# A change to a kernel

A Trainium2 kernel in Tile. Each change is traced through the code before it is run; then its result is given, and at the end why.

## The inputs

From the reference program:

~~~python
kernel_name = 'mk_perceiver_d2_seqx_r8_276f8c'
~~~

The reference program's inputs, by name, type and shape:

~~~text
x: float32 [8, 64, 512]
ctx_4096: float32 [8, 1601, 512]
L0_xattn_Wq: float32 [512, 4096]
L0_xattn_bq: float32 [4096]
L0_xattn_Wkv: float32 [512, 2048]
L0_xattn_bkv: float32 [2048]
L0_xattn_Wo: float32 [4096, 512]
L0_xattn_bo: float32 [512]
L0_attn_W_in: float32 [2048, 512]
L0_attn_conv_w: float32 [1024, 4]
L0_attn_conv_b: float32 [1024]
L0_attn_W_x: float32 [64, 1024]
L0_attn_W_dt: float32 [1024, 32]
L0_attn_b_dt: float32 [1024]
L0_attn_A_log: float32 [1024, 16]
L0_attn_D: float32 [1024]
L0_attn_W_out: float32 [512, 1024]
L0_ffn_weight: float32 [512, 512]
L0_ffn_bias: float32 [512]
L1_attn_wq: float32 [512, 512]
L1_attn_wk: float32 [512, 512]
L1_attn_wv: float32 [512, 512]
L1_attn_wo: float32 [512, 512]
L1_ffn_w_gate: float32 [8, 170, 64]
L1_ffn_w_up: float32 [8, 170, 64]
L1_ffn_w_down: float32 [8, 64, 170]
~~~

## The kernel

This version passes the check below. Parts that the changes do not touch are left out, as marked.

~~~python
from contextlib import ExitStack
import concourse.bass as bass
import concourse.tile as tile
from concourse import mybir
from concourse.masks import make_identity
from concourse._compat import with_exitstack
FP = mybir.dt.float32
FR = mybir.dt.float32r
AF = mybir.ActivationFunctionType
ALU = mybir.AluOpType
AX = mybir.AxisListType
PSUM = bass.MemoryType.PSUM
DRAM = bass.MemoryType.DRAM
P = 128
D = 512
NC = 4
T = 64
LK = 1601
LP = 1602
NKV = 8
G = 4
NT = 13
TAIL = LK - 12 * P
BLK = [(0, 384), (384, 384), (768, 384), (1152, 450)]
LB = 3
DIN = 1024
NCH = 8
NST = 16
HO = 1360
H8 = 170
NDN = 11
ISC = 128.0 ** -0.5
LAST_STAGE = 6
PINNED = ("vector", "scalar", "gpsimd")
WOB = 3
KVB, OB, MB = 4, 1, 1
VB, SB = 16, 11
VPLAN = ((), (0,), (1, 2), (3,), (4, 5), (6,), (7,), (8,), (9, 10), (11,), (12,), ())
KPLAN = (1, 2, None, 3, None, 0)
CPLAN = (0, 1, 2, None, None, 3)
AVPLAN = ((), (), (0, 1, 2, 3), (4, 5, 6, 7), (8, 9, 10, 11), (12,))
EXPLAN = ((0,), (1, 2), (3,), (4, 5), (6,), ())
BUFS = {"a2": 5, "lv": 3, "bc": 1, "xpad": 1, "b2": 5, "b4": 2, "w2": 3, "xr": 2}
BUFS_TAIL = {"a2": 6, "du": 2, "bc": 2, "xpad": 4, "s4": 11, "kb": 3, "b2": 8, "b4": 3, "w2": 12, "xr": 2}
def rows_of(t):
    return TAIL if t == 12 else P
class Late:
    def __init__(self, kernel, eng):
        self.kernel, self.tc, self.eng = kernel, kernel.tc, eng
    def __getattr__(self, name):
        f = getattr(self.eng, name)
        if not self.kernel.pinning:
            return f
        return lambda *a, **k: self.tc.keep_in_program_order(f(*a, **k))
class Side:
    def __init__(self, kernel, engines):
        self.nc = kernel.tc.nc
        self.late = {e: Late(kernel, getattr(self.nc, e)) for e in engines}
    def __getattr__(self, name):
        return self.late.get(name) or getattr(self.nc, name)
class Kernel:
    def __init__(self, ctx, tc, ins, out):
        self.ctx, self.tc, self.nc = ctx, tc, tc.nc
        self.i = ins
        self.out = out
        self.B = ins["x"].shape[0] // T
        self.n = 0
        self.pinning = True
        self.flush = False
    def nm(self, s):
        self.n += 1
        return f"{s}_{self.n}"
    def sb(self, tag, shape, dt=FP, bufs=None, pool=None):
        if pool is None:
            pool, bufs = self.ca if tag in MAMBA_TAGS else self.cp, bufs or self.bufs.get(tag)
            if tag in REST and self.tp and not self.tail:
                pool, bufs, tag = self.tp, REST[tag], tag + "_r"
        return pool.tile(shape, dt, name=self.nm(tag), tag=tag, bufs=bufs)
    def split(self, hi, lo, src, bias=None, eng=None):
        nc = self.nc
        eng = eng or nc.vector
        if bias is None:
            nc.scalar.copy(hi, src)
            eng.tensor_tensor(lo, src, hi.bitcast(FP), ALU.subtract)
        else:
            nc.scalar.activation(hi, src, AF.Identity, bias=bias)
            eng.scalar_tensor_tensor(lo, src, bias, hi.bitcast(FP), ALU.add, ALU.subtract)
    def rsqrt(self, out, v, eps, scale, pool, shape, big=None):
        nc = self.nc
        big = shape[1] > 1 if big is None else big
        w = self.sb("a2" if big else "rsq_w", shape, pool=None if big else pool)
        t = self.sb("a2" if big else "rsq_t", shape, pool=None if big else pool)
        eps = eps[: shape[0]]
        nc.scalar.activation(w, v, AF.Ln, bias=eps, scale=scale)
        nc.scalar.activation(w, w, AF.Exp, scale=-0.5)
        if big:
            nc.vector.tensor_scalar(t, v, scale, eps, ALU.mult, ALU.add)
            nc.vector.tensor_tensor(t, t, w, ALU.mult)
        else:
            nc.vector.scalar_tensor_tensor(t, v, eps, w, ALU.add, ALU.mult)
        nc.vector.scalar_tensor_tensor(t, t, -0.5, w, ALU.mult, ALU.mult)
        nc.vector.scalar_tensor_tensor(out, t, 1.5, w, ALU.add, ALU.mult)
    def recip(self, out, w):
        nc = self.nc
        nc.scalar.activation(out, w, AF.Ln)
        nc.scalar.activation(out, out, AF.Exp, scale=-1.0)
        nc.vector.tensor_tensor(w, w, out, ALU.mult)
        nc.vector.scalar_tensor_tensor(out, w, 2.0, out, ALU.subtract, ALU.mult, reverse0=True)
    def layernorm(self, out, x, n, pool):
        nc = self.nc
        st = self.sb("ln_st", [P, 6], pool=pool)
        mv = self.sb("ln_mv", [P, 2], pool=pool)
        rs = self.sb("ln_rs", [P, 1], pool=pool)
        nc.vector.bn_stats(st[:n], x)
        nc.vector.bn_aggr(mv[:n], st[:n])
        self.rsqrt(rs[:n], mv[:n, 1:2], self.eps5, 1.0, pool, [n, 1])
        nc.vector.tensor_scalar(out, x, mv[:n, 0:1], rs[:n], ALU.subtract, ALU.mult)
    def consts(self):
        nc, i = self.nc, self.i
        c = self.ctx.enter_context(self.tc.tile_pool(name="const", bufs=1))
        self.c = c
        self.ident = c.tile([P, P], FP, name="ident")
        make_identity(nc, self.ident)
        self.eps5 = c.tile([P, 1], FP, name="eps5")
        nc.gpsimd.memset(self.eps5, 1e-5)
        self.ones = c.tile([P, P], FP, name="ones")
        nc.gpsimd.memset(self.ones, 1.0)
        self.eps6 = c.tile([P, 1], FP, name="eps6")
        nc.gpsimd.memset(self.eps6, 1e-6)
        def ld(name, shape):
            t = c.tile(shape, FP, name="c_" + name)
            nc.sync.dma_start(out=t, in_=i[name])
            return t
        self.bq = ld("bq", [P, 32])
        self.bk = ld("bk", [P, NKV])
        self.bv = ld("bv", [P, NKV])
    def consts2(self):
        nc, i = self.nc, self.i
        c = self.c
        def ld(name, shape):
            t = c.tile(shape, FP, name="c_" + name)
            nc.sync.dma_start(out=t, in_=i[name])
            return t
        self.cw = ld("conv_w", [P, NCH, 4])
        self.cb = ld("conv_b", [P, NCH])
        self.bdt = ld("b_dt", [P, NCH])
        self.A = ld("A_log", [P, NCH, NST])
        self.Dp = ld("Dp", [P, NCH])
# ... lines 149 to 157 left out
    def scratch(self):
        d = self.ctx.enter_context(self.tc.tile_pool(name="scr", bufs=1, space=DRAM))
        self.d = d
        def t(name, shape):
            return d.tile(shape, FP, name="d_" + name)
        B = self.B
# ... lines 164 to 172 left out
        self.dn_s = [t(f"dn{c}", [P, D]) for c in range(NDN)]
        self.bc_s = [t(f"bc{g}", [32, P]) for g in range(B // 2)]
    def q_ln(self, p):
        nc, i = self.nc, self.i
        self.qp = p
        NQ = self.B * T
        self.qT = p.tile([P, 2, NC, NQ], FR, name="q_lnT", bufs=1)
# ... lines 180 to 203 left out
    def q_split(self, src, w, h=None):
        nc, p = self.nc, self.qp
        t = self.sb("q_w", [P, NC, w], pool=p, bufs=2)
        nc.sync.dma_start(out=t, in_=src)
        h = h or self.sb("q_wh", [P, 2, NC, w], FR, pool=p, bufs=2)
        self.split(h[:, 0], h[:, 1], t)
        return h
    def q_head(self, kv):
        nc, i, p = self.nc, self.i, self.qp
        NQ = self.B * T
        first = kv == 0
        wk = self.sb("wk", [P, 2, NC, P], FR, pool=self.xp, bufs=1) if first else None
        wk = self.q_split(i["Wk"][kv], P, wk)
# ... lines 217 to 245 left out
                wv = self.sb("wv", [P, 2, NC, 256], FR, pool=self.xp, bufs=1) if first else None
# ... lines 247 to 250 left out
    def x_ctx(self, b, k):
        nc = self.nc
        o, w = BLK[k]
        if k == LB:
            t = self.sb("cxt", [P, 2, NC, BLK[LB][1]], FR, pool=self.xp, bufs=1)
        else:
            t = self.sb("cxb", [P, 2, NC, BLK[0][1]], FR, pool=self.xp, bufs=3)
        for c in range(NC):
            st = self.sb("cst", [P, BLK[LB][1]], pool=self.xp, bufs=3)
            nc.sync.dma_start(out=st[:, :w], in_=self.i["ctxT"][b, c, :, o : o + w])
            self.split(t[:, 0, c, :], t[:, 1, c, :], st[:, :w], eng=nc.gpsimd)
        self.ctxb[(b, k)] = t
    def cblk(self, b, k):
        if (b, k) not in self.ctxb:
            self.x_ctx(b, k)
        return self.ctxb[(b, k)]
    def at(self, t):
        blk = min(t // 3, LB)
        return blk, (t - 3 * blk) * P
    def x_v(self, b, j, t):
        nc = self.nc
        if j not in self.wv_t:
            w = self.sb("wv", [P, 2, NC, 256], FR, pool=self.xp, bufs=1)
# ... lines 274 to 276 left out
        ps = self.px.tile([P, D], FP, name=self.nm("v_ps"), tag="kv", bufs=KVB)[:, :256]
# ... lines 278 to 288 left out
    def x_w(self, b, i):
        if (b, i) == (0, 0):
            self.wkt[(b, i)] = self.kpre[0]
            return
        w = self.sb("wk", [P, 2, NC, P], FR, pool=self.xp, bufs=1)
        self.nc.sync.dma_start(out=w.bitcast(FP), in_=self.wk_s[i])
        self.wkt[(b, i)] = w
    def x_q(self, b, i):
        q = self.sb("q", [P, 2, 256], FR, pool=self.xp, bufs=2)
        self.nc.sync.dma_start(out=q.bitcast(FP), in_=self.q_s[i][b].rearrange("p l g t -> p l (g t)"))
        self.q[(b, i)] = q
    def x_k(self, b, i, blk, w):
# ... lines 301 to 303 left out
        ps = self.px.tile([P, D], FP, name=self.nm("k_ps"), tag="kv", bufs=KVB)
# ... lines 305 to 312 left out
    def x_s(self, b, i, st):
        nc = self.nc
        q = self.q[(b, i)]
        S = self.S.setdefault((b, i), [])
# ... lines 317 to 319 left out
        for g in [(2 * st, 2 * st + 1)] + ([(12,)] if st == 5 else []):
            sp = self.px.tile([P, 2, 256], FP, name=self.nm("s_ps"), tag="kv", bufs=KVB)
# ... lines 322 to 338 left out
    def x_max(self, b, i):
        nc = self.nc
        m = self.mf.pop((b, i))
        ps = self.px.tile([P, 2, 256], FP, name=self.nm("m_ps"), tag="m", bufs=MB)
        for h in range(2):
            nc.tensor.transpose(ps[:, 0, h * P : (h + 1) * P], m[:, 0, h * P : (h + 1) * P], self.ident)
        col = self.sb("mc", [P, 2], pool=self.xp, bufs=2)
        nc.vector.tensor_reduce(col, ps[:, 0].rearrange("p (h k) -> p h k", k=P), AX.X, ALU.max, negate=True)
        self.mm[(b, i)] = (ps, col)
    def x_spread(self, b, i):
        ps, col = self.mm[(b, i)]
        for h in range(2):
            self.nc.tensor.matmul(
                ps[:, 1, h * P : (h + 1) * P], lhsT=col[:, h : h + 1].to_broadcast([P, P]), rhs=self.ident, start=True, stop=True
            )
    def x_exp(self, b, i, n):
        nc = self.nc
        ps = self.mm[(b, i)][0]
        S = self.S[(b, i)]
# ... lines 358 to 388 left out
    def x_av(self, b, i, ts):
        nc = self.nc
        if ts[0] == 0:
            self.o[(b, i)] = self.px.tile([P, 2, 256], FP, name=self.nm("o_ps"), tag="o", bufs=OB)
        ps = self.o[(b, i)]
        j, hc = i // 2, (i % 2) * P
        S = self.S[(b, i)]
        for t in ts:
            r = rows_of(t)
            nc.tensor.matmul(ps[:, 0], lhsT=self.v[(b, j, t)][:r, hc : hc + P], rhs=S[t // 2][:r, t % 2], start=t == 0, stop=t == NT - 1)
# ... lines 399 to 415 left out
            ot = self.sb("ot", [P, 1, G, 2, T], pool=self.xp, bufs=OTB)
            nc.scalar.activation(ot[:, 0, :, odd], oav, AF.Identity, bias=self.bv[:, i : i + 1])
        else:
            ot = self.sb("ot", [P, 2, G, 2, T], FR, pool=self.xp, bufs=OTB)
# ... lines 420 to 425 left out
    def x_wo(self, b, i):
        nc = self.nc
        if i == 0:
            x = self.xw.tile([P, D], FP, name=self.nm("x1"), tag="x1")
# ... lines 430 to 435 left out
        ot = self.ot.pop((b, i))
        ps = self.px.tile([P, D], FP, name=self.nm("w_ps"), tag="kv", bufs=KVB)
# ... lines 438 to 463 left out
        def k(u, blk):
            if u and (*u, blk) not in self.kt:
                self.kt[(*u, blk)] = self.x_k(*u, blk, self.wkt[u])
                return 2.13
            return 0
# ... lines 469 to 522 left out
    def total(self, src, tag):
        nc = self.nc
        n = src.shape[1]
        ps = self.acc()
        nc.tensor.matmul(ps[:, :n], lhsT=self.ones, rhs=src, start=True, stop=True)
        t = self.sb(tag, [P, n])
        nc.vector.tensor_copy(t, ps[:, :n])
        return t
    def prep(self):
        nc, i = self.nc, self.i
        self.consts2()
        def hilo(src, dst):
            w = self.sb("b2", [P, D])
            nc.sync.dma_start(out=w, in_=src)
            t = self.sb("b4", [P, 2, D], FR)
            self.split(t[:, 0], t[:, 1], w, eng=nc.gpsimd)
            nc.sync.dma_start(out=dst, in_=t.bitcast(FP))
# ... lines 540 to 544 left out
        for c in range(NC):
            w = self.sb("b2", [P, D])
            nc.sync.dma_start(out=w, in_=i["ffnT"][c])
            pos = self.sb("b2", [P, D])
            nc.vector.tensor_scalar(pos, w, 0.5, None, ALU.is_gt)
            nt = self.sb("b2", [P, D])
            nc.vector.scalar_tensor_tensor(nt, w, -0.5, pos, ALU.is_lt, ALU.subtract)
            t = self.sb("b4", [P, 2, D], FR)
            nc.scalar.activation(t[:, 0], nt, AF.Copy, scale=-1.0)
            nc.sync.dma_start(out=self.ffn_s[c], in_=t[:, 0].bitcast(FP))
            m = self.sb("b2", [P, D])
            nc.vector.tensor_tensor(m, t[:, 0].bitcast(FP), w, ALU.mult)
            nc.vector.tensor_reduce(acc[:, 0, c : c + 1], m, AX.X, ALU.add)
# ... lines 558 to 562 left out
        self.s_ffn = self.c.tile([P, 1], FP, name="s_ffn")
# ... lines 564 to 576 left out
        for m, name in enumerate(("w_gate", "w_up", "w_down")):
            for hf in range(2):
                w = self.sb("b2", [P, D])
                nc.sync.dma_start(out=w[:, :340], in_=i[name][:, hf * 340 : (hf + 1) * 340])
                r = self.sb("po_r", [P, 2])
# ... lines 582 to 586 left out
        self.oct = self.c.tile([P, 3], FP, name="s_oct")
        self.othr = self.c.tile([P, 2, 3], FP, name="s_othr")
# ... lines 589 to 593 left out
        def tern(m, src, sgn, dst, w, ko):
            wt = self.sb("b2", [P, D])
            nc.sync.dma_start(out=wt[:, :w], in_=src)
            pos = self.sb("b2", [P, D])
            nc.vector.tensor_scalar(pos[:, :w], wt[:, :w], self.othr[:, 0, m : m + 1], None, ALU.is_gt)
            nc.vector.scalar_tensor_tensor(pos[:, :w], wt[:, :w], self.othr[:, 1, m : m + 1], pos[:, :w], ALU.is_lt, ALU.subtract)
            t = self.sb("b2", [P, D], FR)
            o = ko[1]
            nk = w // o
# ... lines 603 to 618 left out
        for k in range(NKV):
            for g in range(G):
                hilo(i["Wo"][k * G + g], self.wo_s[k][:, g])
                yield 1.5
    def lnT(self, x, n, hl=True, tg="b2"):
        ln = self.sb(tg, [P, D])
        self.layernorm(ln, x, P, self.cp)
        return self.trT(ln, n, hl, tg)
    def trT(self, ln, n, hl=True, tg="b2"):
        nc = self.nc
        tp = self.acc().rearrange("p (c t) -> p c t", t=P)
        for c in range(NC):
            nc.tensor.transpose(tp[:, c, :], ln[:, c * P : (c + 1) * P], self.ident)
        if hl:
            r = self.sb("b4", [P, 2, NC, P], FR)
            self.split(r[:, 0], r[:, 1], tp)
            return lambda c, a: r[:, a, c, :]
        r = self.sb(tg, [P, NC, P], FP)
        nc.scalar.copy(r, tp)
        return lambda c, a: r[:, c, :]
    def acc(self):
        return self.pc.tile([P, D], FP, name=self.nm("acc"), tag="acc", bufs=self.accb)
    def silu(self, x, e, r):
        nc = self.nc
        nc.scalar.activation(e, x, AF.Exp, scale=-1.0)
        nc.vector.tensor_scalar(e, e, 1.0, 1e38, ALU.add, ALU.min)
        self.recip(r, e)
        nc.vector.tensor_tensor(x, x, r, ALU.mult)
    def lin(self, lt, wts, N=D, exact=False, tg="w2"):
        ps = self.acc()[:, :N]
        for c, w in enumerate(wts):
            self.mm3(ps, lambda a: lt(c, a), w, N, c == 0, c == len(wts) - 1, exact, tg)
        return ps
    def mm32(self, ps, x, wt, start, stop):
        w = self.sb("w2", [P, D])
        self.nc.sync.dma_start(out=w, in_=wt)
        self.nc.tensor.matmul(ps, lhsT=x, rhs=w, start=start, stop=stop)
    def mm3(self, ps, lhsT, wt, N, start, stop, exact=False, tg="w2"):
        nc = self.nc
        if exact:
# ... lines 659 to 672 left out
    def chain(self, gi, bs):
# ... lines 674 to 677 left out
        def ffn(x, xo):
            fb = self.sb("b2", [P, D])
            nc.sync.dma_start(out=fb, in_=i["ffn_b"])
            nc.gpsimd.tensor_tensor(fb, fb, x, ALU.add)
            ps = self.lin(self.lnT(x, n), self.ffn_s, exact=True)
            yield 6
            nc.vector.scalar_tensor_tensor(xo, ps, self.s_ffn, fb, ALU.mult, ALU.add)
            yield 3
# ... lines 686 to 688 left out
            lambda x, xo: self.xattn1(bs, x, xo),
            self.attn1,
            self.ffn1,
        ]
        for f in blocks[: LAST_STAGE - 1]:
            xo = self.sb("xr", [P, D])
            yield from f(x, xo)
            x = xo
        nc.sync.dma_start(out=self.out[r0 : r0 + n, :], in_=x)
    def mamba(self, gi, x, xo):
        nc, i = self.nc, self.i
        tail = self.tail
        lt = self.lnT(x, P, hl=False, tg="a2")
        u = self.sb(self.tv, [P, NCH, 2, T])
        gs = 2 if tail else 4
        def proj(m):
            w = self.sb(self.tw, [P, NC, P])
            nc.sync.dma_start(out=w, in_=i["W_inT"][m])
            ps = self.acc()
            for k in range(NC):
                nc.tensor.matmul(ps[:, :P], lhsT=w[:, k, :], rhs=lt(k, 0), start=k == 0, stop=k == NC - 1)
            return ps[:, :P].rearrange("p (b t) -> p b t", t=T)
        def gate(c, z):
            nc.scalar.copy(z[:, c % 4], proj(NCH + c))
            if c % gs == gs - 1:
                self.silu(z[:, c % 4 - gs + 1 : c % 4 + 1], self.sb("a2", [P, gs, 2, T]), self.sb("a2", [P, gs, 2, T]))
        for c in range(NCH):
            psv = proj(c)
            xp = self.sb("xpad", [P, 2, T + 3])
            nc.gpsimd.memset(xp[:, :, 0:3], 0.0)
            nc.scalar.copy(xp[:, :, 3:], psv)
            uc = u[:, c]
            nc.scalar.activation(uc, xp[:, :, 0:T], AF.Identity, bias=self.cb[:, c : c + 1], scale=self.cw[:, c, 0:1])
            if not tail:
                yield 1
            for t in range(1, 4):
                nc.vector.scalar_tensor_tensor(uc, xp[:, :, t : t + T], self.cw[:, c, t : t + 1], uc, ALU.mult, ALU.add)
            yield 2 if tail else 1
            if c % gs == gs - 1:
                self.silu(u[:, c - gs + 1 : c + 1], self.sb("a2", [P, gs, 2, T]), self.sb("a2", [P, gs, 2, T]))
                yield gs
        wx = self.sb(self.tw, [P, NCH, 64])
        nc.sync.dma_start(out=wx, in_=i["W_xT"])
        ps = self.acc()
        for c in range(NCH):
            nc.tensor.matmul(ps[:64, :P], lhsT=wx[:, c, :], rhs=u[:, c].rearrange("p b t -> p (b t)"), start=c == 0, stop=c == NCH - 1)
        sm = self.sb("sm", [64, P], bufs=1)
        nc.scalar.copy(sm, ps[:64, :P])
        sq = self.sb("a2", [64, P])
        nc.vector.tensor_tensor(sq, sm, sm, ALU.mult)
        ps2 = self.acc()
        nc.tensor.matmul(ps2[:64, :P], lhsT=self.rblk, rhs=sq, start=True, stop=True)
        rs = self.sb("a2", [64, P])
        self.rsqrt(rs, ps2[:64, :P], self.eps6, self.rmean, self.cp, [64, P])
        nc.vector.tensor_tensor(sm, sm, rs, ALU.mult)
        nc.sync.dma_start(out=self.bc_s[gi], in_=sm[32:64])
        yield 3
        if tail:
            z = self.sb(self.tv, [P, NCH, 2, T])
            for c in range(NCH):
                gate(c, z[:, c // 4 * 4 : c // 4 * 4 + 4])
                yield 1.5
        dt = self.sb(self.tv, [P, NCH, 2, T])
        for h in range(2):
            ps = self.acc()
            wdt = self.sb(self.tw, [32, D])
            nc.sync.dma_start(out=wdt, in_=i["W_dtT"][:, h * D : (h + 1) * D])
            for c in range(4):
                cs = slice(c * P, (c + 1) * P)
                nc.tensor.matmul(ps[:, cs], lhsT=wdt[:, cs], rhs=sm[:32], start=True, stop=True)
            for c in range(4):
                k = 4 * h + c
                nc.scalar.activation(dt[:, k], ps[:, c * P : (c + 1) * P].rearrange("p (b t) -> p b t", t=T), AF.Identity, bias=self.bdt[:, k : k + 1])
                if c % gs == gs - 1:
                    self.softplus(dt[:, k - gs + 1 : k + 1], [P, gs, 2, T], nc.vector if tail and k < SPV else nc.gpsimd)
                    yield gs * 2
        HS = self.hs
        nh = NST // HS
        dus = None if tail else self.sb(self.tv, [P, NCH, 2, T])
        def bcast(sh):
            bc = self.sb("bc", [P, 2, HS, 2, T])
            for a in range(2):
                r = a * NST + sh * HS
                nc.sync.dma_start(
                    out=bc[:, a].rearrange("p s b t -> p (s b t)"),
                    in_=self.bc_s[gi][r : r + HS].rearrange("r t -> (r t)")[None, :].to_broadcast([P, HS * P]),
                )
            return bc
        def scan(c, sh, bc):
            da = self.sb(self.td, [P, HS, 2, T])
            for s in range(HS):
                k = sh * HS + s
                nc.scalar.activation(da[:, s], dt[:, c], AF.Exp, scale=self.A[:, c, k : k + 1])
            nc.gpsimd.memset(da[:, :, :, 0:1], 0.0)
            du = dus[:, c]
            if sh == 0:
                nc.gpsimd.tensor_tensor(du, dt[:, c], u[:, c], ALU.mult)
            h = self.sb(self.ts, [P, HS, 2, T])
            nc.gpsimd.tensor_tensor(h, bc[:, 0], du[:, None].to_broadcast([P, HS, 2, T]), ALU.mult)
            yield 1
            hf, df = h.rearrange("p s b t -> p (s b t)"), da.rearrange("p s b t -> p (s b t)")
            nc.vector.tensor_tensor_scan(hf, df, hf, 0.0, ALU.mult, ALU.add)
            yield 1
            (nc.gpsimd if c % 2 else nc.vector).tensor_tensor(h, h, bc[:, 1], ALU.mult)
            yield 1
            y = da[:, 0]
            nc.vector.tensor_reduce(y.rearrange("p b t -> p (b t)"), h.rearrange("p s b t -> p (b t) s"), AX.X, ALU.add)
            nc.vector.scalar_tensor_tensor(u[:, c], u[:, c], self.Dp[:, c : c + 1] if sh == 0 else 1.0, y, ALU.mult, ALU.add)
            yield 1
        wps = None
        if tail:
            CS = 4
            bcs = [bcast(sh) for sh in range(nh)]
            das = [self.acc().rearrange("p (s b t) -> p s b t", s=CS, b=2) for _ in range(2)]
            for da in das:
                nc.scalar.activation(da[:, :, :, 0:1], self.ident[:, : 2 * CS].rearrange("p (s b o) -> p s b o", s=CS, o=1), AF.Copy, scale=0.0)
            hp = self.acc()
            yp = [self.acc() for _ in range(2)]
            wps = self.acc()
            def finish(c):
                uc = u[:, c]
                y = yp[c % 2][:, :P].rearrange("p (b t) -> p b t", t=T)
                nc.vector.scalar_tensor_tensor(uc, uc, self.Dp[:, c : c + 1], y, ALU.mult, ALU.add)
                nc.gpsimd.tensor_tensor(uc, uc, z[:, c], ALU.mult)
                self.mamba_out(c, uc, wps)
            for c in range(NCH):
                du = self.sb("du", [P, 2, T])
                nc.gpsimd.tensor_tensor(du, dt[:, c], u[:, c], ALU.mult)
                for k0 in range(0, NST, CS):
                    da = das[k0 // CS % 2]
                    for s in range(CS):
                        nc.scalar.activation(da[:, s, :, 1:], dt[:, c, :, 1:], AF.Exp, scale=self.A[:, c, k0 + s : k0 + s + 1])
                    bc, o = bcs[k0 // HS], k0 % HS
                    if o == 0:
                        h8 = self.sb(self.ts, [P, HS, 2, T])
                    h = h8[:, o : o + CS]
                    hf = h.rearrange("p s b t -> p (s b t)")
                    (nc.vector if c < HV else nc.gpsimd).tensor_tensor(h, bc[:, 0, o : o + CS], du[:, None].to_broadcast([P, CS, 2, T]), ALU.mult)
                    eng, hs = (nc.gpsimd, hf) if k0 == CS else (nc.vector, hp)
                    nc.vector.tensor_tensor_scan(hs, da.rearrange("p s b t -> p (s b t)"), hf, 0.0, ALU.mult, ALU.add)
                    eng.tensor_tensor(hf, hs, bc[:, 1, o : o + CS].rearrange("p s b t -> p (s b t)"), ALU.mult)
                    for s in range(CS):
                        nc.tensor.matmul(
                            yp[c % 2][:, :P], lhsT=self.ident, rhs=h[:, s].rearrange("p b t -> p (b t)"), start=k0 + s == 0, stop=k0 + s == NST - 1
                        )
                    if c and k0 == CS:
                        finish(c - 1)
                    yield 15 / 4
            finish(NCH - 1)
        else:
            for sh in range(nh):
                bc = bcast(sh)
                for c in range(NCH):
                    yield from scan(c, sh, bc)
            wps = self.acc()
            for c in range(NCH):
                if c % 4 == 0:
                    z = self.sb("a2", [P, 4, 2, T])
                gate(c, z)
                yield 0.8
                if c % 4 == 3:
                    uc = u[:, c - 3 : c + 1]
                    nc.vector.tensor_tensor(uc, uc, z, ALU.mult)
                    for k in range(c - 3, c + 1):
                        self.mamba_out(k, u[:, k], wps)
                        yield 1
        nc.vector.tensor_tensor(xo, wps, x, ALU.add)
    def mamba_out(self, c, uc, ps):
        yt = self.sb("a2", [P, 2, P], FR)
        self.split(yt[:, 0, :], yt[:, 1, :], uc.rearrange("p b t -> p (b t)"))
        self.mm3(ps, lambda a: yt[:, a, :], self.wout_s[c], D, c == 0, c == NCH - 1, tg=self.t4)
    def softplus(self, x, shape, eng):
        nc = self.nc
        z = self.sb("a2", shape)
        w = self.sb("a2", shape)
        l = self.sb("a2", shape)
        q = self.sb("a2", shape) if self.tail else w
        nc.scalar.activation(z, x, AF.Abs)
        nc.scalar.activation(z, z, AF.Exp, scale=-1.0)
        nc.vector.tensor_scalar(w, z, 1.0, None, ALU.add)
        nc.scalar.activation(l, w, AF.Ln)
        nc.vector.scalar_tensor_tensor(w, w, -1.0, z, ALU.add, ALU.subtract)
        nc.vector.tensor_tensor(l, l, w, ALU.subtract)
        eng.tensor_scalar(q, z, 1.0 / 3.0, -0.5, ALU.mult, ALU.add)
        eng.tensor_tensor(q, q, z, ALU.mult)
        eng.tensor_scalar(q, q, 1.0, None, ALU.add)
        eng.tensor_tensor(q, q, z, ALU.mult)
        nc.vector.tensor_tensor(q, q, l, ALU.subtract)
        nc.vector.scalar_tensor_tensor(q, z, 2e-3, q, ALU.is_lt, ALU.mult)
        nc.vector.tensor_tensor(l, l, q, ALU.add)
        nc.vector.scalar_tensor_tensor(x, x, 0.0, l, ALU.max, ALU.add)
    def xattn1(self, bs, x, xo):
        nc, i = self.nc, self.i
        lt = self.lnT(x, P, hl=False)
        GW = [(0, (256, 256)), (1, (256, 256)), (2, (192, 192)), (2, (194,))]
        SW = [512, 512, 577]
        TS = ((0, 4), (4, 8), (8, NT))
        def scores(k, b):
            q0 = k * T
            if self.tail:
                s = self.sb("bc", [T, LP])
                S = [s[:, :512], s[:, 512:1024], s[:, 1024:]]
            else:
                S = [self.sb("b2", [T, 512]), self.sb("b2", [T, 512]), self.sb("b2", [T, 578])]
            o = 0
            for m, ws in GW:
                ps = self.acc()
                e = 0
                for w in ws:
                    cx = self.sb(self.tc4, [P, NC, 256])
                    nc.sync.dma_start(out=cx[:, :, :w], in_=i["ctxT"][b, :, :, o + e : o + e + w].rearrange("c p k -> p c k"))
                    for c in range(2):
# ... lines 901 to 909 left out
                    if self.tail:
                        yield 2
                lo = self.sb("b2", [T, D])
                nc.scalar.copy(lo[:, :e], ps[T:, :e])
                so = o - 512 * m
# ... lines 915 to 923 left out
            for m in range(3):
                nc.scalar.activation(S[m][:, : SW[m]], S[m][:, : SW[m]], AF.Exp, bias=nm[:, 3:4], accum_out=sm2[:, m : m + 1])
            sm = sm2[:, 3:4]
            nc.vector.tensor_reduce(sm, sm2[:, 0:3], AX.X, ALU.add)
            nc.vector.reciprocal(sm, sm)
            yield 3
            return S, sm
        def values(k, b, S, sm):
            q0 = k * T
            pts = []
            for m, (t0, t1) in enumerate(TS):
                pt = self.sb("b2", [P, 5, T])
                tp = self.acc().rearrange("p (t q) -> p t q", q=T)
                for t in range(t0, t1):
# ... lines 938 to 946 left out
            for t in range(0, NT, 2):
                two = t + 1 < NT
                r = rows_of(t)
                cx = self.sb(self.tc4, [P, 2, D])
                if two:
                    nc.sync.dma_start(out=cx, in_=i["ctxN"][b, t * P : (t + 2) * P, :].rearrange("(u p) d -> p u d", p=P))
# ... lines 953 to 961 left out
            if not self.tail:
                yield NT
            ta = self.sb("b2", [T, D])
            nc.scalar.copy(ta, ps[T:])
            nc.vector.tensor_tensor(ta, ps[:T], ta, ALU.add)
            if q0 == 0:
                nc.vector.scalar_tensor_tensor(xo[:T], ta, sm, x[:T], ALU.mult, ALU.add)
            else:
                tb = self.sb("b2", [P, D])
                nc.scalar.activation(tb[q0 : q0 + T], ta, AF.Copy, scale=sm)
                nc.vector.tensor_tensor(xo[q0 : q0 + T], tb[q0 : q0 + T], x[q0 : q0 + T], ALU.add)
            yield 2
# ... lines 974 to 979 left out
        else:
            for k, b in enumerate(bs):
                S, sm = yield from scores(k, b)
                yield from values(k, b, S, sm)
    def attn1(self, x, xo):
        nc = self.nc
# ... lines 986 to 988 left out
        def proj(m):
            if not tail:
                return self.lin(lt, self.wat_s[m], tg=self.t4)
            ps = self.acc()
            for c in range(NC):
                self.mm32(ps, lt(c, 0), w32[m, c], c == 0, c == NC - 1)
            return ps
        tr = []
        for m in (1, 0):
            ps = proj(m)
            t1 = self.sb("b2", [P, D])
            nc.scalar.activation(t1, ps, AF.Copy, scale=self.rot[:, 0:1])
            r = self.sb("b2", [P, D])
            psv = ps.rearrange("p (d two) -> p d two", two=2)
            tv = t1.rearrange("p (d two) -> p d two", two=2)
            rv = r.rearrange("p (d two) -> p d two", two=2)
            nc.vector.scalar_tensor_tensor(rv[:, :, 0], psv[:, :, 1], self.rot[:, 1:2], tv[:, :, 0], ALU.mult, ALU.add)
            nc.vector.scalar_tensor_tensor(rv[:, :, 1], psv[:, :, 0], self.rot[:, 2:3], tv[:, :, 1], ALU.mult, ALU.add)
            tp = self.acc().rearrange("p (c t) -> p c t", t=P)
            for c in range(NC):
                nc.tensor.transpose(tp[:, c, :], r[:, c * P : (c + 1) * P], self.ident)
            t = self.sb(self.tl, [P, NC, P])
            nc.scalar.copy(t, tp)
            tr.append(t)
            yield 4
        kT, qT = tr
        ps = proj(2)
        vb = self.sb("b4", [P, 16, 2, 32])
        nc.gpsimd.memset(vb, 0.0)
        for h2 in range(2):
# ... lines 1019 to 1023 left out
        yield 4
        ot = self.sb("b4", [P, 1, NC, P]) if tail else self.sb("b4", [P, 2, NC, P], FR)
        def scores(c):
            sp = self.acc()
            spv = sp.rearrange("p (h t) -> p h t", t=T)
            if self.tail:
                nc.tensor.matmul(spv, lhsT=self.ident, rhs=self.causal[:, None, :].to_broadcast([P, 8, T]), start=True, stop=False)
            kbs = [self.sb(self.tk, [P, 8, T]) for _ in range(2)]
            for k, kb in enumerate(kbs):
                (nc.vector if self.tail and c == 0 and k else nc.gpsimd).tensor_tensor(
                    kb, kT[:, c, k * T : (k + 1) * T][:, None, :].to_broadcast([P, 8, T]), self.hmask[:, :, None].to_broadcast([P, 8, T]), ALU.mult
                )
            for k, kb in enumerate(kbs):
# ... lines 1037 to 1042 left out
                )
            s = self.sb("b2", [P, 8, T])
            m = self.sb("a1m", [P, 8], bufs=4)
            if self.tail:
# ... lines 1047 to 1057 left out
        def values(c, s):
            tp = self.acc().rearrange("p (k q) -> p k q", q=P)
            sf = s.rearrange("p h t -> p (h t)")
            for k in range(NC):
                nc.tensor.transpose(tp[:, k, :], sf[:, k * P : (k + 1) * P], self.ident)
            pT = self.sb("b2", [P, NC, P])
            nc.scalar.copy(pT, tp)
            op = self.acc()
# ... lines 1066 to 1073 left out
        def wo(c):
            if tail:
                self.mm32(ps, ot[:, 0, c], w32[3, c], c == 0, c == NC - 1)
            else:
                self.mm3(ps, lambda a: ot[:, a, c], self.wat_s[3][c], D, c == 0, c == NC - 1, tg=self.t4)
        ahead = self.ahead
        ss = []
# ... lines 1081 to 1097 left out
    def ffn1(self, x, xo):
# ... lines 1099 to 1102 left out
        def lins(o, w):
# ... lines 1104 to 1112 left out
            for m in range(2):
                ps = pss[m] if self.tail else self.lin(lt, [g[:, m, o : o + w] for g in self.gu_s], N=w, exact=True)
                t = self.sb("b2", [P, D])
                nc.scalar.activation(t[:, :w], ps, AF.Copy, scale=self.oct[:, m : m + 1])
                gu.append(t)
                yield 2
            gus[o] = gu
        def act(o, w):
            e = self.sb("b2", [P, D])
            h = gus[o][0]
            self.silu(h[:, :w], e[:, :w], self.sb("b2", [P, D])[:, :w])
            nc.vector.tensor_tensor(h[:, :w], h[:, :w], gus[o][1][:, :w], ALU.mult)
            yield 3
        def down(o, w):
            h = gus[o][0]
            nk = (w + P - 1) // P
            if w % P:
                nc.gpsimd.memset(h[:, w : nk * P], 0.0)
            tp = self.acc().rearrange("p (c t) -> p c t", t=P)
            for c in range(nk):
                nc.tensor.transpose(tp[:, c, :], h[:, c * P : (c + 1) * P], self.ident)
            ht = self.sb("b4", [P, 2, NC, P], FR)
            self.split(ht[:, 0, :nk], ht[:, 1, :nk], tp[:, :nk])
            for c in range(nk):
                cc = o // P + c
                self.mm3(dn, lambda a: ht[:, a, c, :], self.dn_s[cc], D, cc == 0, cc == NDN - 1, True, self.tn)
            yield 4
        cols = ((0, 512), (512, 512), (1024, 336))
        steps = FFN_TAIL if self.tail else tuple((f, k) for k in range(3) for f in "lad")
        for f, k in steps:
            yield from {"l": lins, "a": act, "d": down}[f](*cols[k])
        nc.vector.scalar_tensor_tensor(xo, dn, self.oct[:, 2:3], x, ALU.mult, ALU.add)
    def setup(self, **env):
        self.__dict__.update(env)
    def run(self):
        nc, tc, ctx = self.nc, self.tc, self.ctx
        nc.scalar.preload_act_table_set("natural_log_exp_and_others")
        self.setup(bufs=BUFS, accb=2, hs=4, tail=False, ahead=1, **TAGS)
        self.pc = ctx.enter_context(tc.tile_pool(name="pc", bufs=2, space=PSUM))
        xctx = ctx.enter_context(ExitStack())
        self.px = xctx.enter_context(tc.tile_pool(name="px", bufs=2, space=PSUM))
        self.consts()
        self.scratch()
        self.xw = ctx.enter_context(tc.tile_pool(name="xw", bufs=2))
        self.xp = xctx.enter_context(tc.tile_pool(name="xp", bufs=2))
        qctx = ctx.enter_context(ExitStack())
        self.q_ln(qctx.enter_context(tc.tile_pool(name="qp", bufs=2, side="right")))
        B = self.B
        sizes = GROUPS.get(B) or [1] * B
        groups, k = [], 0
        for m in sizes:
            groups.append(list(range(k, k + m)))
            k += m
        self.place = {b: (k * T, len(g) * T) for g in groups for k, b in enumerate(g)}
        side, self.tp = [], None
        def start(gen, now, cost, end):
            env = {k: getattr(self, k) for k in ENV}
            if not self.tail:
                env["nc"] = Side(self, PINNED)
            side.append({"gen": gen, "cost": cost, "got": 0.0, "t0": now, "end": end, "env": env})
        def advance(now):
            base = {k: getattr(self, k, None) for k in ENV}
            for c in list(side):
                self.setup(**c["env"])
                goal = c["cost"] * min(1.0, (now - c["t0"]) / max(c["end"] - c["t0"], 1e-9))
                if now >= c["end"]:
                    goal = 1e9
                while c["got"] < goal:
                    try:
                        c["got"] += next(c["gen"])
                    except StopIteration:
                        if PRINT_COST:
                            print("side", c["got"])
                        side.remove(c)
                        break
            self.setup(**base)
        gi, now, xdone = 0, 0.0, 0.0
        for cost, fin in self.x_all(list(range(B))):
            xdone += cost
            if not self.flush:
                advance(xdone / X_COST)
            if fin == 0:
                qctx.close()
                self.cp = ctx.enter_context(tc.tile_pool(name="cp", bufs=2, side="right"))
                actx = ctx.enter_context(ExitStack())
                self.ca = actx.enter_context(tc.tile_pool(name="ca", bufs=2, side="right"))
                start(self.prep(), xdone / X_COST, PREP_COST, PREP_END)
            if fin is not None and gi < len(groups) and groups[gi][-1] == fin:
                g = groups[gi]
                now = xdone / X_COST
                last = gi == len(groups) - 1
                if last:
                    self.pinning = False
                    xctx.close()
                    actx.close()
                    self.pc = ctx.enter_context(tc.tile_pool(name="pt", bufs=3, space=PSUM))
                    self.ca = self.cp = self.tp = ctx.enter_context(tc.tile_pool(name="tp", bufs=2))
                    self.setup(bufs=BUFS_TAIL, accb=6, hs=8, tail=True, ahead=2, **TAGS_TAIL)
                start(self.chain(gi, g), now, CHAIN_COST, now + SPAN[gi])
                if last:
                    side.insert(0, side.pop())
                gi += 1
        while side:
            now += 0.01
            advance(now)
TAGS = {"tw": "a2", "ts": "a2", "td": "a2", "tc4": "b4", "tk": "b2", "t4": "w2", "tl": "b2", "tn": "w2", "tv": "lv"}
TAGS_TAIL = {"tw": "w2", "ts": "s4", "td": "s4", "tc4": "s4", "tk": "kb", "t4": "s4", "tl": "s4", "tn": "w2", "tv": "s4"}
ENV = ("nc", "cp", "ca", "pc", "bufs", "accb", "hs", "tail", "ahead", *TAGS)
GROUPS = {8: [2, 2, 2, 2], 2: [2]}
SPAN = [3.1,3.1,2.6,0.2]
PREP_END = 2.8
MAMBA_TAGS = ("a2", "lv", "bc", "xpad", "sm")
FFN_TAIL = (("l", 0), ("l", 1), ("a", 0), ("l", 2), ("a", 1), ("d", 0), ("a", 2), ("d", 1), ("d", 2))
REST = {"w2":8,"b4":3}
OTB = 1
SPV, HV = 2, 1
X_COST = 236.0
PREP_COST = 168.0
PRINT_COST = False
CHAIN_COST = 377.0
@with_exitstack
def perceiver_kernel(ctx: ExitStack, tc: tile.TileContext, ins, out: bass.AP):
    Kernel(ctx, tc, ins, out).run()
def _oct():
    import numpy as np
    triples = [(1, 2, 3), (1, 4, 5), (1, 7, 6), (2, 4, 6), (2, 5, 7), (3, 4, 7), (3, 6, 5)]
    J = np.zeros((8, 8), np.int64)
    S = np.zeros((8, 8), np.float32)
    def put(j, i, k, s):
        J[i, k], S[i, k] = j, s
    put(0, 0, 0, 1.0)
    for i in range(1, 8):
        put(0, i, i, 1.0)
        put(i, 0, i, 1.0)
        put(i, i, 0, -1.0)
    for a, b, c in triples:
        for x, y, z in ((a, b, c), (b, c, a), (c, a, b)):
            put(x, y, z, 1.0)
            put(y, x, z, -1.0)
    return J, S
def _layout(inp):
    import numpy as np
    f = np.float32
    B = inp["x"].shape[0]
    r = {}
    r["x"] = inp["x"].reshape(B * T, D)
    cx = inp["ctx_4096"]
    r["ctxN"] = cx
    ct = np.zeros((B, D, LP), f)
    ct[:, :, :LK] = np.transpose(cx, (0, 2, 1))
    r["ctxT"] = ct.reshape(B, NC, P, LP)
    r["Wq"] = inp["L0_xattn_Wq"].reshape(NC, P, NKV, D).transpose(2, 1, 0, 3)
    r["bq"] = inp["L0_xattn_bq"].reshape(32, P).T
    wkv = inp["L0_xattn_Wkv"].reshape(NC, P, 2 * NKV * P)
    r["Wk"] = wkv[:, :, : NKV * P].reshape(NC, P, NKV, P).transpose(2, 1, 0, 3)
    r["Wv"] = wkv[:, :, NKV * P :].reshape(NC, P, NKV // 2, 256).transpose(2, 1, 0, 3)
    r["bk"] = inp["L0_xattn_bkv"][: NKV * P].reshape(NKV, P).T
    r["bv"] = inp["L0_xattn_bkv"][NKV * P :].reshape(NKV, P).T
    r["Wo"] = inp["L0_xattn_Wo"].reshape(32, P, D)
    r["bo"] = np.broadcast_to(inp["L0_xattn_bo"][None], (P, D))
    r["W_inT"] = inp["L0_attn_W_in"].reshape(16, P, NC, P).transpose(0, 3, 2, 1)
    r["W_inN"] = inp["L0_attn_W_in"].T.reshape(NC, P, 2 * DIN)
    r["conv_w"] = inp["L0_attn_conv_w"].reshape(NCH, P, 4).transpose(1, 0, 2)
    r["conv_b"] = inp["L0_attn_conv_b"].reshape(NCH, P).T
    r["W_xT"] = inp["L0_attn_W_x"].reshape(64, NCH, P).transpose(2, 1, 0)
    r["W_dtT"] = inp["L0_attn_W_dt"].T
    r["b_dt"] = inp["L0_attn_b_dt"].reshape(NCH, P).T
    r["A_log"] = inp["L0_attn_A_log"].reshape(NCH, P, NST).transpose(1, 0, 2)
    r["Dp"] = inp["L0_attn_D"].reshape(NCH, P).T
    r["W_outT"] = inp["L0_attn_W_out"].T.reshape(NCH, P, D)
    r["ffnT"] = inp["L0_ffn_weight"].T.reshape(NC, P, D)
    r["ffn_b"] = np.broadcast_to(inp["L0_ffn_bias"][None], (P, D))
    r["attnT"] = np.stack([inp["L1_attn_" + w].T.reshape(NC, P, D) for w in ("wq", "wk", "wv", "wo")])
    J, S = _oct()
    for name, key in (("gateM", "w_gate"), ("upM", "w_up")):
        w = inp["L1_ffn_" + key][J]
        r[name] = w.transpose(0, 3, 1, 2).reshape(NC, P, HO)
        r[key] = inp["L1_ffn_" + key].reshape(P, 680)
    w = inp["L1_ffn_w_down"][J].transpose(0, 3, 1, 2).reshape(HO, D)
    dn = np.zeros((NDN * P, D), f)
    dn[:HO] = w
    r["downM"] = dn.reshape(NDN, P, D)
    r["w_down"] = inp["L1_ffn_w_down"].reshape(P, 680)
    rows = np.arange(D) // 64
    r["sgn_in"] = (-S[rows]).reshape(NC, P, 8).transpose(1, 0, 2)
    sd = np.zeros((NDN * P, 8), f)
    sd[:HO] = -S[np.arange(HO) // H8]
    r["sgn_dn"] = sd.reshape(NDN, P, 8).transpose(1, 0, 2)
    t = np.tile(np.arange(T, dtype=f), 2)
    r["rot"] = np.stack([np.cos(t), -np.sin(t), np.sin(t)], axis=1).astype(f)
    q = np.tile(np.arange(T), 2)[:, None]
    r["causal"] = np.where(np.arange(T)[None] <= q, 0.0, -1e30).astype(f)
    r["hmask"] = (np.arange(P)[:, None] // 16 == np.arange(8)[None]).astype(f)
    grp = np.array([0] * 32 + [1] * 16 + [2] * 16)
    r["rblk"] = (grp[:, None] == grp[None]).astype(f)
    r["rmean"] = (1.0 / np.array([32.0] * 32 + [16.0] * 32))[:, None].astype(f)
    return {k: np.ascontiguousarray(v) for k, v in r.items()}
def kernel(**inputs):
    import numpy as _np
    import concourse.bacc as _bacc
    import concourse.tile as _tile
    from concourse import mybir as _mybir
    from concourse.bass_utils import run_bass_kernel_spmd as _run
    nc = _bacc.Bacc("TRN2", target_bir_lowering=False, num_devices=1)
    arrays, ins = {}, {}
    for name, a in _layout({k: _np.asarray(v) for k, v in inputs.items()}).items():
        arrays[f"in_{name}_dram"] = a
        ins[name] = nc.dram_tensor(f"in_{name}_dram", a.shape, _mybir.dt.from_np(a.dtype), kind="ExternalInput").ap()
    B = inputs["x"].shape[0]
    out = nc.dram_tensor("out_0_dram", (B * T, D), _mybir.dt.from_np(_np.dtype("float32")), kind="ExternalOutput").ap()
    with _tile.TileContext(nc, schedule_with_timeline_sim=True) as tc:
        perceiver_kernel(tc, ins, out)
    r = _run(nc, [arrays], core_ids=[0])
    return r.results[0]["out_0_dram"].reshape(B, T, D)
~~~

## The check

Each version is built for the chip and then run in the instruction-level simulator with its race detector on. The run must end, and the outputs must be finite and agree with the reference within bounds. A version can fail by a data race, a semaphore race, a deadlock, NaN or inf, wrong values, a read of memory that it has not written, or a refusal by the build. The simulator fills memory that was never written with NaN and refuses most reads of bytes that still belong to an earlier tile. Tile gives a tile its slot at its first write; tiles of one tag take their slots in the order in which the code first writes them, while other ready work may be reordered; a deadlock over slots is found when the kernel is built.

## Change 1, to the kernel above

~~~diff
--- before.py
+++ after.py
@@ -40,7 +40,7 @@
 CPLAN = (0, 1, 2, None, None, 3)
 AVPLAN = ((), (), (0, 1, 2, 3), (4, 5, 6, 7), (8, 9, 10, 11), (12,))
 EXPLAN = ((0,), (1, 2), (3,), (4, 5), (6,), ())
-BUFS = {"a2": 5, "lv": 3, "bc": 1, "xpad": 1, "b2": 5, "b4": 2, "w2": 3, "xr": 2}
+BUFS = {"a2": 5, "y": 2, "lv": 3, "bc": 1, "xpad": 1, "b2": 5, "b4": 2, "w2": 3, "xr": 2}
 BUFS_TAIL = {"a2": 6, "du": 2, "bc": 2, "xpad": 4, "s4": 11, "kb": 3, "b2": 8, "b4": 3, "w2": 12, "xr": 2}
 def rows_of(t):
     return TAIL if t == 12 else P
@@ -791,7 +791,7 @@
             yield 1
             (nc.gpsimd if c % 2 else nc.vector).tensor_tensor(h, h, bc[:, 1], ALU.mult)
             yield 1
-            y = da[:, 0]
+            y = self.sb("y", [P, 2, T])
             nc.vector.tensor_reduce(y.rearrange("p b t -> p (b t)"), h.rearrange("p s b t -> p (b t) s"), AX.X, ALU.add)
             nc.vector.scalar_tensor_tensor(u[:, c], u[:, c], self.Dp[:, c : c + 1] if sh == 0 else 1.0, y, ALU.mult, ALU.add)
             yield 1
@@ -1221,7 +1221,7 @@
 GROUPS = {8: [2, 2, 2, 2], 2: [2]}
 SPAN = [3.1,3.1,2.6,0.2]
 PREP_END = 2.8
-MAMBA_TAGS = ("a2", "lv", "bc", "xpad", "sm")
+MAMBA_TAGS = ("a2", "y", "lv", "bc", "xpad", "sm")
 FFN_TAIL = (("l", 0), ("l", 1), ("a", 0), ("l", 2), ("a", 1), ("d", 0), ("a", 2), ("d", 1), ("d", 2))
 REST = {"w2":8,"b4":3}
 OTB = 1
~~~

### Trace

1. The diff, hunk by hunk.
- Hunk 1: `BUFS` gains `"y": 2`, two slots for a new SBUF tag; `BUFS_TAIL` is untouched.
- Hunk 2: in `scan`, `y` moves from the slice `da[:, 0]` (tag `a2`) to a new tile `self.sb("y", [P, 2, T])`, fp32.
- Hunk 3: `MAMBA_TAGS` gains `"y"`, which selects pool `ca`. No PSUM bank, engine or instruction count changes.

2. Pool and slot count. `sb` runs `pool, bufs = self.ca if tag in MAMBA_TAGS else self.cp, bufs or self.bufs.get(tag)`. For `"y"` this gives `ca` and 2. `REST` holds only `w2` and `b4`, so no redirection to `tp` happens.

3. Is `"y"` ever looked up in `BUFS_TAIL`? `scan` is called only in the `else:` of `if tail:`. Non-tail chains carry `bufs=BUFS` in their `env`. The tail's own `y` in `finish` is a local view of `yp`, in a different closure. The lookup never meets `BUFS_TAIL`.

4. Shapes. Old `da` is `[P, HS, 2, T]` with `hs=4`, so `da[:, 0]` is `[128, 2, 64]`. The new tile is `[128, 2, 64]`, 512 bytes per partition. `y.rearrange("p b t -> p (b t)")` gives `[128, 128]`, and the input `h.rearrange("p s b t -> p (b t) s")` is `[128, 128, 4]` reduced over `s`. `u[:, c]` is `[128, 2, 64]`, the same shape as `y`.

5. Who writes `y` before its read? `nc.vector.tensor_reduce(y..., AX.X, ALU.add)` writes all 128 columns on 128 partitions. The next line, `scalar_tensor_tensor(u[:, c], u[:, c], ..., y, ALU.mult, ALU.add)`, is its only reader. Did the old form rely on `da`'s contents? The reduce names `y` only as output; the Trainium skill, page "DVE: scalar operands, raw-bit mode, write accounting and state across instructions", says an add reduce folds from the first element, so the destination is no seed. Values are identical in both versions.

6. Same-engine read-after-write. The Trainium skill, page "VectorE: DVE Perf Modes", warns that the drain does not make such a pair safe without a semaphore. Both instructions name tile `y`, outside any critical section, so Tile tracks the dependency and places the wait. All operands are SBUF fp32 starting at partition 0, so the two-input quadrant hang cannot form.

7. Slots by hand. `nh = 16 // 4 = 4`, `NCH = 8`: 32 trips per chain.
- Trip (0,0): one slot of two, freed after its `scalar_tensor_tensor`.
- Trip (0,1): a free slot, possibly while trip (0,0) still holds the other.
- Trip (0,2): needs trip (0,0)'s or (0,1)'s reader finished, both earlier in the code.
- Trip (2,3) and the last, (3,7): the same pattern.
Deadlock? No `yield` lies between allocation, write and read, so interleaved chains cannot trace anything in between. The reader needs only `u[:, c]`, `Dp` and `y`, all written by earlier lines, and takes no slot itself. No cycle can pass through `y`.

8. Effect on `a2`. Formerly `da` lived until the final `scalar_tensor_tensor`; now its last reader is `tensor_tensor_scan(hf, df, hf, ...)`. The slot frees earlier, with 5 slots still, so slot pressure only falls. The next writer, a ScalarE `activation` or another `a2` user, waits on the release, which depends on all accessors of `da`.

9. Pool lifetime. At `last`, `actx.close()` closes `ca`, while earlier chains keep the old `ca` in `env`. Could chain 2 request `y` afterwards? Every `scan` trip first allocates `da` and `h` from `a2`, also in `ca`, at most three yields earlier, and `gate` and `mamba_out` allocate `a2` tiles after the last trip. A `y` request after the close would imply later `a2` requests after the close. With B = 2 there is one group, it is the tail, and `y` is never allocated. The timing of `fin` comes from `x_all`, which is left out.

10. Space. `ca` by tag: `a2` 5×2048 = 10240, `lv` 3×4096 = 12288, `bc` 1×4096, `xpad` 536 plus padding, `sm` 512; about 27.0 KiB, now plus 2×512 = 1024 bytes. It coexists with `const`, `xw`, `xp` and `cp`, whose tiles are partly left out (`consts2`, `x_k`, `x_s`, `x_v`, `x_exp`), so the total cannot be formed. The tight counts (`"bc": 1`, `wk` and `wv` at one slot) suggest little headroom. `ca` closes before `tp` opens, so the tail phase gains nothing.

11. Weighing. No fault is certain. The riskiest new access is the read of `y` in `scalar_tensor_tensor`, closed by the full write in the `tensor_reduce` line just above it. The one open risk is a build refusal for 1024 extra bytes of SBUF per partition, which the printed lines cannot settle. The forecast is a pass, with lack of space as the likeliest alternative.

Verdict before the run: it passes the check (chance of passing: 80 in 100).

### Result

The version passed the check. It also gave the right result on a Trainium2 chip.

## Why change 1 passed

A near version deadlocked:

~~~text
DeadlockException: Deadlock detected!
Tile x1_3129_16925 (needed by I-16926, InstDMACopy from kernel.py::431) is waiting for a slot of tag 'x1' of pool 'xw' (bufs=2); all of that tag's slots are held by x1_1863_10266, x1_668_4125.
Tile w2_2061_11369 (needed by I-11371, InstDMACopy from kernel.py::668) is waiting for a slot of tag 'w2' of pool 'cp' (bufs=3); all of that tag's slots are held by w2_2050_11328, w2_2051_11329, w2_2060_11368.
Tile a2_1364_7529 (needed by I-7537, InstTensorScalarPtr from kernel.py::54) is waiting for a slot of tag 'a2' of pool 'ca' (bufs=3); all of that tag's slots are held by a2_1232_6854, a2_1365_7530, a2_1366_7531.
[cut]
~~~

From that version to this one:

~~~diff
--- before.py
+++ after.py
@@ -41,5 +41,5 @@
 AVPLAN = ((), (), (0, 1, 2, 3), (4, 5, 6, 7), (8, 9, 10, 11), (12,))
 EXPLAN = ((0,), (1, 2), (3,), (4, 5), (6,), ())
-BUFS = {"d": 2, "a2": 3, "y": 2, "lv": 3, "bc": 1, "xpad": 1, "b2": 5, "b4": 2, "w2": 3, "xr": 2}
+BUFS = {"a2": 5, "y": 2, "lv": 3, "bc": 1, "xpad": 1, "b2": 5, "b4": 2, "w2": 3, "xr": 2}
 BUFS_TAIL = {"a2": 6, "du": 2, "bc": 2, "xpad": 4, "s4": 11, "kb": 3, "b2": 8, "b4": 3, "w2": 12, "xr": 2}
 def rows_of(t):
@@ -1216,5 +1216,5 @@
             now += 0.01
             advance(now)
-TAGS = {"tw": "a2", "ts": "a2", "td": "d", "tc4": "b4", "tk": "b2", "t4": "w2", "tl": "b2", "tn": "w2", "tv": "lv"}
+TAGS = {"tw": "a2", "ts": "a2", "td": "a2", "tc4": "b4", "tk": "b2", "t4": "w2", "tl": "b2", "tn": "w2", "tv": "lv"}
 TAGS_TAIL = {"tw": "w2", "ts": "s4", "td": "s4", "tc4": "s4", "tk": "kb", "t4": "s4", "tl": "s4", "tn": "w2", "tv": "s4"}
 ENV = ("nc", "cp", "ca", "pc", "bufs", "accb", "hs", "tail", "ahead", *TAGS)
@@ -1222,5 +1222,5 @@
 SPAN = [3.1,3.1,2.6,0.2]
 PREP_END = 2.8
-MAMBA_TAGS = ("d", "a2", "y", "lv", "bc", "xpad", "sm")
+MAMBA_TAGS = ("a2", "y", "lv", "bc", "xpad", "sm")
 FFN_TAIL = (("l", 0), ("l", 1), ("a", 0), ("l", 2), ("a", 1), ("d", 0), ("a", 2), ("d", 1), ("d", 2))
 REST = {"w2":8,"b4":3}
~~~

The new tile is safe by itself. `tensor_reduce` writes all of `y`, the next line is its only reader, and no `yield` or allocation lies between them.

The weak place was the edited `BUFS` line, and `"a2": 5` keeps it right. The rule, stated with the check and seen in the message: a tile takes its slot at its first write, and a tag whose slots are all held by tiles that still await a reader cannot serve another.

In non-tail `mamba`, the tile behind `lt = self.lnT(x, P, hl=False, tg="a2")` is held until the last `gate`. Then `rs = self.sb("a2", [64, P])` is declared, and `rsqrt` adds `w` and `t` under `a2`, as `shape[1] > 1`. `rs` is first written by `scalar_tensor_tensor(out, t, 1.5, w, ...)`, which reads both. One chain thus needs four tiles at once.

The near version has `"a2": 3`. Its message shows a2_1364_7529 waiting on an InstTensorScalarPtr, with slots held by a2_1365_7530, a2_1366_7531 and a2_1232_6854. The consecutive numbers fit `rs`, `w` and `t`; the older tile is likely that of `lt`. Neither `w` nor `t` can be released before that instruction runs. The `x1` and `w2` waits likely follow from this stall. The build found it, so no program reached a chip. Four slots: not run.

The trace in hindsight. Steps 5 and 7 decided it: `y` is written in full before its only read, and nothing is traced in between. Step 8 settled `a2` by comparison, five slots kept and `da` released earlier. It did not count the four tiles live in `rsqrt`, which is where the near version stalled. Step 9 rested on the left-out `x_all`, and step 10 on left-out tiles and a guess of little headroom. The build accepting the kernel settles both doubts: the extra 1024 bytes per partition fit, and no request for `y` was refused.

To carry over. When an edit touches the slot counts of a shared tag, count the tiles of that tag live at each first write, including long-held tiles and a helper's scratch tiles. An output first written by an instruction that reads two scratch tiles of the same tag needs a slot while both are held.
